# A change to a kernel

A Trainium2 kernel in raw Bass. Each change is traced through the code before it is run; then its result is given, and at the end why.

## The inputs

From the reference program:

~~~python
kernel_name = 'mk_decoder_preln_d2_seqx_r8_d2a8e2'
~~~

The reference program's inputs, by name, type and shape:

~~~text
x: float32 [16, 128, 128]
ctx_512: float32 [16, 120, 64]
L0_attn_W_in: float32 [128, 512]
L0_attn_W_delta: float32 [256, 256]
L0_attn_b_delta: float32 [256]
L0_attn_W_B: float32 [256, 16]
L0_attn_W_C: float32 [256, 16]
L0_attn_A_log: float32 [256, 16]
L0_attn_D_param: float32 [256]
L0_attn_W_out: float32 [256, 128]
L0_xattn_Wq: float32 [128, 128]
L0_xattn_bq: float32 [128]
L0_xattn_Wk: float32 [64, 128]
L0_xattn_bk: float32 [128]
L0_xattn_Wv: float32 [64, 128]
L0_xattn_bv: float32 [128]
L0_ffn_w_router: float32 [128, 8]
L0_ffn_w1: float32 [8, 128, 256]
L0_ffn_w3: float32 [8, 128, 256]
L0_ffn_w2: float32 [8, 256, 128]
L0_ffn_sw1: float32 [128, 256]
L0_ffn_sw3: float32 [128, 256]
L0_ffn_sw2: float32 [256, 128]
L1_attn_omega: float32 [1, 1, 256]
L1_attn_Win: float32 [512, 128]
L1_attn_Wl: float32 [256, 256]
L1_attn_bl: float32 [256]
L1_attn_Wv: float32 [256, 256]
L1_attn_bv: float32 [256]
L1_attn_Wout: float32 [128, 256]
L1_xattn_Wq: float32 [128, 128]
L1_xattn_bq: float32 [128]
L1_xattn_Wk: float32 [64, 128]
L1_xattn_bk: float32 [128]
L1_xattn_Wv: float32 [64, 128]
L1_xattn_bv: float32 [128]
L1_xattn_Wo: float32 [128, 128]
L1_xattn_bo: float32 [128]
L1_ffn_gate_wi: float32 [128, 512]
L1_ffn_gate_bi: float32 [512]
L1_ffn_gate_wo: float32 [512, 128]
L1_ffn_gate_bo: float32 [128]
L1_ffn_exp_wi: float32 [8, 128, 512]
L1_ffn_exp_bi: float32 [8, 512]
L1_ffn_exp_wo: float32 [8, 512, 128]
L1_ffn_exp_bo: float32 [8, 128]
~~~

## The kernel

This version passes the check below. Parts that the changes do not touch are left out, as marked.

~~~python
import numpy as np
import concourse.bass as bass
from concourse import mybir
from contextlib import ExitStack
F32 = mybir.dt.float32
BF16 = mybir.dt.bfloat16
F32R = mybir.dt.float32r
ALU = mybir.AluOpType
ACT = mybir.ActivationFunctionType
AX = mybir.AxisListType
P = 128
B, T, D = 16, 128, 128
N = B * T
GB = 4
NG = B // GB
GT = GB * T
DI = 256
HI = DI // P
NS = 16
LK, DC = 120, 64
E = 8
# ... lines 22 to 25 left out
NH, DK = 16, 8
HQ = 4
EPS = 1e-5
SELU_L = 1.0507009873554805
# ... lines 30 to 33 left out
def decoder_program(nc, a, out):
    with ExitStack() as ctx:
# ... lines 36 to 40 left out
        X = sb("X", [P, B, D])
        LN = sb("LN", [P, 2, N])
        xn = LN[:, 0, :].rearrange("p (b d) -> p b d", b=B)
        xnT = LN[:, 1, :]
        stats = sb("stats", [P, B, 6])
        mv = sb("mv", [P, B, 2])
        rstd = sb("rstd", [P, B])
        mhalf = sb("mhalf", [P, B])
        ident = sb("ident", [P, P])
        ones = sb("ones", [P, P])
        sel = sb("sel", [3 * 32, 32, P], BF16)
        bc3 = sb("bc3", [3 * 32, N], BF16)
# ... lines 53 to 56 left out
        router = sb("router", [P, 6, B, E])
        cw0 = sb("cw0", [P, B, E + 1])
        cw1 = sb("cw1", [P, B, E])
        small = sb("small", [P, 4, B])
        coef = sb("coef", [P, 4, HI])
# ... lines 62 to 86 left out
        xhl = sb("xhl", [P, 2, N], F32R)
        whl = sb("whl", [P, 2, 2, GT], F32R)
        with nc.sbuf_tensor("G", [P, 6, HI, N], F32) as G:
            pass
        qhl = sb("qhl", [P, HI, N], F32R)
        sb("over_G1_to_G4", [P, 4, HI, N])
        kz = sb("kz", [P, 2, 2, HQ * LK], F32R)
# ... lines 94 to 104 stand in the diff
            "w_done", "dots_in", "vl_done", "r_dot", "r_s", "r_r", "r_acc", "r_g", "r_h", "r_lm", "g1_ready", "d_out", "d_res",
            "hq_mm", "hq_ev", "hq_lo", "hk_mm", "hk_ev", "hk_split", "hv_mm", "hv_ev", "bo_mm", "bo_ev", "bo_add", "kz_ready", "vz_ready",
            "hs_mm", "hs_sub", "hs_exp", "hs_inv", "hs_norm", "ht_mm", "ht_ev", "ho_mm", "ho_ev", "hw_mm", "hw_res",
# ... lines 108 to 117 left out
                self.eng.wait_ge(self.s, self.n)
# ... lines 119 to 124 stand in the diff
        gb = lambda g: slice(g * GB, (g + 1) * GB)
        GBUF = lambda i: G[:, i, :, :]
        uT, zT, dT, duT = (GBUF(i) for i in range(4))
        yT = GBUF(4)
        tmpT = GBUF(5)
# ... lines 130 to 134 left out
        kT = G[:, 0, 1, 0:B * LK].rearrange("p (b k) -> p b k", b=B)
        vS = G[:, 1, 0, :].rearrange("p (b d) -> p b d", b=B)
# ... lines 137 to 160 left out
        def bank(i, n=1):
            return ps[:, i:i + n, :]
# ... lines 163 to 169 stand in the diff
            def load(s, pairs):
                for name, src in pairs:
                    sp.dma_start(w[name][:], src).then_inc(S[s], 16)
            load("w_mamba", (("W_in", tiles(a["W_in"])), ("W_delta", half(a["W_delta"])), ("b_delta", a["b_delta"]),
                             ("W_BC", half(a["W_BC"])), ("A_log", half(a["A_log"])), ("D_param", a["D_param"]),
                             ("W_out", half(a["W_out"])), ("omega", a["omega"])))
            load("w_ctx", (("ctxT", a["ctxT"]), ("Wq0", a["Wq0"]), ("bq0", a["bq0"]), ("Wk0", a["Wk0"]),
                           ("Wv0", a["Wv0"]), ("router0", a["router0"])))
            load("w_lru", (("Win1", tiles(a["Win1"])), ("Wl", half(a["Wl"])), ("bl", a["bl"]),
                           ("Wv", half(a["Wv"])), ("bv", a["bv"]), ("Wout1", half(a["Wout1"]))))
            load("w_att", (("Wq1", a["Wq1"]), ("bq1", a["bq1"]), ("Wk1", a["Wk1"]), ("Wv1", a["Wv1"]),
                           ("Wo1", a["Wo1"]), ("bo1", row(a["bo1"]))))
            load("w_gate", (("gate_wi", tiles(a["gate_wi"])), ("gate_bi", a["gate_bi"]),
                            ("gate_wo", half(a["gate_wo"])), ("gate_bo", row(a["gate_bo"])),
                            ("exp_bi", a["exp_bi"]), ("exp_bo", a["exp_bo"])))
# ... lines 185 to 200 left out
            for e in range(E):
                if e >= 2:
                    sp.wait_ge(S["down1"], NG * (e - 1))
                expert1(e % 2, "w_e1b" if e % 2 else "w_e1a", e)
            for g in range(NG):
                sp.wait_ge(S["res1"], NG * (E - 1) + g + 1)
                sp.dma_start(out.rearrange("b t d -> t b d")[:, gb(g), :], X[:, gb(g), :]).then_inc(S["out_sent"], 16)
            sp.wait_ge(S["out_sent"], 16 * NG)
        @block.gpsimd
# ... lines 210 to 222 stand in the diff
                part = sel[32 * k:32 * k + 32, :, :]
                step(gp.affine_select(out=part, in_=part, compare_op=ALU.not_equal, fill=1.0, base=0,
                                      pattern=[[-1, 32], [0, P]], channel_multiplier=1))
# ... lines 226 to 228 left out
            step(gp.affine_select(out=tri[:], in_=tri[:], compare_op=ALU.is_gt, fill=0.0, base=0,
                                  pattern=[[1, E], [-1, E]], channel_multiplier=0))
            for r in range(P // 32):
                part = hmask[32 * r:32 * r + 32, :]
                step(gp.affine_select(out=part, in_=part, compare_op=ALU.is_ge, fill=0.0, base=0,
# ... lines 234 to 246 stand in the diff
                    i, j = g * NS + n, n % 2
                    pool.wait_ge(S["b_copied"], i + 1)
                    if i >= 2:
                        pool.wait_ge(S["scanned"], i - 1)
                    gp.tensor_tensor(
                        dBu[:, j, :].rearrange("p (h n) -> p h n", h=HI), duT[:, :, gcols(g)],
                        Bsb[:, j:j + 1, :].broadcast_to([P, HI, GT]), ALU.mult).then_inc(S["drive"], 1)
# ... lines 254 to 306 left out
            for b in range(B):
# ... lines 308 to 315 left out
                for q in range(2):
                    hh = slice(8 * q, 8 * q + 8)
# ... lines 318 to 323 stand in the diff
            split(N_GATE, w["gate_wi"][:].rearrange("p m n -> p (m n)"))
            def split_e1(e):
                pool.wait_ge(S["w_e1b" if e % 2 else "w_e1a"], 32 * (e // 2 + 1))
                if e >= 2:
                    pool.wait_ge(S["up1_mm"], M1 * NG * (e - 1))
# ... lines 329 to 335 stand in the diff
        def _(act):
            sc = nc.scalar
            step = Chain(act, S["act_step"])
# ... lines 339 to 350 stand in the diff
                    act.wait_ge(S["in_mm"], 4 * g + m + 1)
                    dst = uT if m < HI else zT
                    sc.activation(dst[:, m % HI, gcols(g)], bank(4 + m)[:, 0, :], ACT.Silu).then_inc(S["in_silu"], 1)
            for g in range(NG):
                for m in range(HI):
# ... lines 356 to 364 stand in the diff
                    act.wait_ge(S["drive"], i - 1)
                sc.copy(Bsb[:, i % 2, :], bank(4)[:, 0, :]).then_inc(S["b_copied"], 1)
            b_copy(0)
            for g in range(NG):
                act.wait_ge(S["dl_done"], 2 * g + 1)
                for n in range(NS):
# ... lines 371 to 373 left out
                    if i >= 2:
                        act.wait_ge(S["scanned"], i - 1)
                    for m in range(HI):
                        sc.activation(
# ... lines 378 to 390 stand in the diff
                    sc.activation(pr[:, g * GB + b, :], bank(g)[:, 0, b * LK:(b + 1) * LK], ACT.Exp,
                                  bias=small[:, 1, g * GB + b:g * GB + b + 1],
                                  accum_out=small[:, 2, g * GB + b:g * GB + b + 1]).then_inc(S["sc_exp"], 1)
            xnT_copy(2)
            act.wait_ge(S["rt_sub"], 1)
            sc.activation(router[:, 1, :, :], router[:, 0, :, :], ACT.Exp).then_inc(S["rt_exp"], 1)
            for i in range((E + 1) * NG):
                for m in range(M0):
                    k = M0 * i + m
                    act.wait_ge(S["up_mm"], k + 1)
# ... lines 401 to 409 stand in the diff
                for m in range(4):
                    act.wait_ge(S["xz_mm"], 4 * g + m + 1)
                    sc.copy((xi if m < HI else z1)[:, m % HI, gcols(g)], bank(4 + m)[:, 0, :]).then_inc(S["xz_ev"], 1)
# ... lines 413 to 447 left out
            for b in range(-1, B):
                if b >= 1:
                    head_out_copy(b - 1)
                for q in range(2):
# ... lines 452 to 457 left out
                    if b + 1 < B:
# ... lines 459 to 462 left out
                        sc.activation(e1[:, 8 * q:8 * q + 8, :], p1[:, 8 * q:8 * q + 8, :], ACT.Exp,
                                      scale=float(DK) ** -0.5).then_inc(S["hs_exp"], 1)
            head_out_copy(B - 1)
            xnT_copy(5)
            def selu(i, slot, banks, lin_bias, exp_bias, mm_s, act_s):
                for m in range(M1):
                    act.wait_ge(S[mm_s], M1 * i + m + 1)
                    sc.activation(G[:, 0, slot, m * GT:(m + 1) * GT], banks[:, m, :], ACT.Exp, bias=exp_bias[m])
                    sc.activation(G[:, 1, slot, m * GT:(m + 1) * GT], banks[:, m, :], ACT.Relu, bias=lin_bias[m],
                                  scale=SELU_L).then_inc(S[act_s], 1)
# ... lines 473 to 485 left out
        @block.vector
# ... lines 487 to 508 stand in the diff
                step(v.tensor_tensor(pair[:, 0], vo, vb, ALU.is_equal))
                step(v.tensor_tensor(pair[:, 1], vo, vb, ALU.is_gt))
                tb = tri[:].unsqueeze(1).broadcast_to([P, B, E, E])
                step(v.tensor_tensor(pair[:, 0], pair[:, 0], tb, ALU.mult))
                step(v.tensor_tensor(pair[:, 0], pair[:, 0], pair[:, 1], ALU.add))
                step(v.tensor_reduce(router[:, 2], pair[:, 0], AX.X, ALU.add))
                step(v.tensor_scalar(router[:, 3], router[:, 2], 1.5, None, ALU.is_lt))
                step(v.tensor_tensor(router[:, 4], router[:, 3], val, ALU.mult))
# ... lines 517 to 551 stand in the diff
                    dve.wait_ge(S["decay"], HI * i + HI)
                    dve.wait_ge(S["drive"], i + 1)
                    v.tensor_tensor_scan(hst[:, j, :], bank(2 * j, 2).rearrange("p h n -> p (h n)"), dBu[:, j, :], 0.0,
                                         ALU.mult, ALU.add).then_inc(S["scanned"], 1)
                    dve.wait_ge(S["scanned"], i + 1)
                    dve.wait_ge(S["c_bcast"], i + 1)
                    if i >= 2:
                        dve.wait_ge(S["y_acc"], i - 1)
# ... lines 560 to 576 stand in the diff
                                ALU.max, negate=True).then_inc(S["sc_max"], 1)
# ... lines 578 to 600 stand in the diff
                for b in range(GB):
# ... lines 602 to 605 left out
            for i in range((E + 1) * NG + 1):
                if i < (E + 1) * NG:
                    if i >= 2:
                        dve.wait_ge(S["down0"], i - 1)
                    for m in range(M0):
# ... lines 611 to 626 stand in the diff
                    dve.wait_ge(S["v2_mm"], HI * g + m + 1)
                    v.tensor_scalar(vv[:, m, gcols(g)], bank(2 - 2 * m)[:, 0, :], w["bv"][:, m:m + 1], None, ALU.add)\
                        .then_inc(S["v2_ev"], 1)
                dve.wait_ge(S["v2_ev"], HI * (g + 1))
                v.tensor_tensor(sq[:, :, gcols(g)], vv[:, :, gcols(g)], vv[:, :, gcols(g)], ALU.mult).then_inc(S["sq_done"], 1)
# ... lines 632 to 652 left out
            def to_next(t, k):
                src = lamvl.rearrange("p i h (b t) -> p i h b t", b=B)[:, :, :, :, bass.ds(t + 1, 1)]
# ... lines 655 to 678 left out
            for t in range(T - UR + 1, T):
                advance(t, t % UR, last=t == T - 1)
            dve.wait_ge(S["r_h"], T - 1)
# ... lines 682 to 693 stand in the diff
                                       ALU.add, ALU.subtract).then_inc(S["hq_lo"], 1)
            def head_sums(b, q):
# ... lines 696 to 700 left out
                v.reciprocal(small[:, 3, hh], small[:, 2, hh]).then_inc(S["hs_inv"], 1)
            for b in range(B + 2):
                for q in range(2):
                    if q == 0 and 1 <= b <= B:
                        head_sums(b - 1, 1)
                    if b < B:
# ... lines 707 to 716 left out
                        ins.then_inc(S["hs_sub"], 1)
                    if q and b < B:
                        head_sums(b, 0)
                if b >= 2:
                    c = b - 2
                    dve.wait_ge(S["hw_mm"], c + 1)
# ... lines 723 to 730 stand in the diff
            def selu_sum(i, slot, a_s, h_s):
                dve.wait_ge(S[a_s], M1 * (i + 1))
                step(v.tensor_scalar(G[:, 0, slot, :], G[:, 0, slot, :], 1.0, 1.0, ALU.min, ALU.subtract))
                v.scalar_tensor_tensor(G[:, 2, slot, :], G[:, 0, slot, :], SELU_LA, G[:, 1, slot, :], ALU.mult,
                                       ALU.add).then_inc(S[h_s], 1)
# ... lines 736 to 766 left out
            for i in range(E * NG + 1):
# ... lines 768 to 771 left out
                if i >= 1:
                    if i > NG:
                        dve.wait_ge(S["res1"], i - NG)
                    add_expert(i - 1, cw1, (i - 1) // NG, "down1", "res1")
# ... lines 776 to 787 stand in the diff
                        ins = mm(bank(o)[:, 0, b * width:(b + 1) * width], lhs(k, b), rhs(k), start=k == 0, stop=k == ks - 1)
                return ins
            def up(out, n, m, g):
                for k, (i, j) in enumerate(PARTS):
# ... lines 792 to 808 stand in the diff
                        pe.wait_ge(S["dl_relu"], HI * (g - 2) + m + 1)
                    for k in range(HI):
# ... lines 811 to 821 stand in the diff
                   start=True, stop=True).then_inc(S[s], 1)
            def b_ahead(n, g, i):
                pe.wait_ge(S["b_copied"], i + 2)
                broadcast(4, n, g, "b_bcast")
            def c_row(n, g, i):
                pe.wait_ge(S["hc"], i)
                broadcast(5, n + NS, g, "c_bcast")
            def y_sum(i, j, last=False):
                pe.wait_ge(S["hc"], i + 1)
# ... lines 831 to 837 left out
            for g in range(NG):
# ... lines 839 to 852 left out
                y_sum(i0 + NS - 1, 1, last=True)
            for g in range(NG):
# ... lines 855 to 875 stand in the diff
                ins.then_inc(S["sc_mm"], 1)
            for g in range(NG):
                pe.wait_ge(S["sc_exp"], GB * (g + 1))
                pe.wait_ge(S["v_ev"], g + 1)
# ... lines 880 to 882 left out
            for g in range(NG):
                pe.wait_ge(S["pt_ev"], g + 1)
# ... lines 885 to 891 stand in the diff
                    ins = mm(bank(7)[:, 0, b * E:(b + 1) * E], xnT[:, b * T:(b + 1) * T], w["router0"][:], start=True, stop=True)
            ins.then_inc(S["rt_mm"], 1)
            for i in range((E + 1) * NG + 1):
                e, g = divmod(i, NG)
                if i < (E + 1) * NG:
                    if g == 0:
                        pe.wait_ge(S["w_split"], N_E0 + e + 1)
                    if i == 0:
                        pe.wait_ge(S["ln_lo"], 2 * NG)
# ... lines 901 to 907 left out
                if i >= 1:
                    c = i - 1
                    pe.wait_ge(S["hid0"], M0 * (c + 1))
                    if c >= 2:
                        pe.wait_ge(S["res0"], c - 1)
# ... lines 913 to 923 stand in the diff
                    up(bank(4 + m)[:, 0, :], N_WIN1, m, g).then_inc(S["xz_mm"], 1)
            def lam_or_v(g, wt, banks, done, freed):
                for m in range(HI):
# ... lines 927 to 931 left out
                    ins.then_inc(S[done], 1)
# ... lines 933 to 967 left out
            for g in range(NG):
                pe.wait_ge(S["g1_ready"], g + 1)
                down(g, HI, lambda k, b: nb[:, k, (g * GB + b) * T:(g * GB + b + 1) * T], lambda k: w["Wout1"][:, k, :], g)\
                    .then_inc(S["d_out"], 1)
            pe.wait_ge(S["w_att"], 16 * 6)
            for g in range(NG):
# ... lines 974 to 979 stand in the diff
                ins.then_inc(S["hv_mm"], 1)
            pe.wait_ge(S["hv_ev"], 1)
# ... lines 982 to 988 stand in the diff
            def head_scores(b, q):
# ... lines 990 to 1013 left out
            for b in range(B):
                for q in range(2):
# ... lines 1016 to 1023 left out
                    for h in range(8):
                        ins = nc.tensor.transpose(bank(4 + h // 4)[0:LK, 0, (h % 4) * T:(h % 4 + 1) * T], n1[:, 8 * q + h, :], ident[:])
# ... lines 1026 to 1032 stand in the diff
                for b in range(GB):
                    o = bank(4 + g)[:, 0, b * D:(b + 1) * D]
                    for m in range(M1):
                        mm(o, G[:, 2, g % 2, m * GT + b * T:m * GT + (b + 1) * T], w["gate_wo"][:, m, :], start=m == 0, stop=False)
                    ins = mm(o, ones[0:1, :], w["gate_bo"][:], start=False, stop=True)
# ... lines 1038 to 1049 stand in the diff
            pe.wait_ge(S["gl_cw"], 1)
            for g in range(NG):
# ... lines 1052 to 1081 left out
def kernel(**inputs):
# ... lines 1083 to 1103 left out
    for name, src in (("Win1", "Win"), ("Wl", "Wl"), ("Wv", "Wv"), ("Wout1", "Wout")):
# ... lines 1105 to 1116 left out
    res = nc.dram_tensor("out_0_dram", (B, T, D), F32, kind="ExternalOutput").ap()
# ... lines 1118 to 1120 left out
~~~

## The check

Each version is built for the chip and then run in the instruction-level simulator with its race detector on. The run must end, and the outputs must be finite and agree with the reference within bounds. A version can fail by a data race, a semaphore race, a deadlock, NaN or inf, wrong values, a read of memory that it has not written, or a refusal by the build. The simulator fills memory that was never written with NaN and refuses most reads of bytes that still belong to an earlier tile.

## Change 1, to the kernel above

~~~diff
--- before.py
+++ after.py
@@ -94,11 +94,11 @@
         ew1 = R[:, 0, :, :].rearrange("p s (w n) -> p s w n", w=2)
         S = {}
         for name in (
-            "x_in", "w_mamba", "w_ctx", "w_lru", "w_att", "w_gate", "w_e0a", "w_e0b", "w_e1a", "w_e1b", "out_sent",
-            "const", "const_step", "dve_step", "act_step", "pool_step",
+            "x_in0", "x_in1", "x_in2", "x_in3", "w_mamba", "w_ctx", "w_lru", "w_att", "w_gate", "w_e0a", "w_e0b", "w_e1a", "w_e1b", "out_sent",
+            "const", "const_rest", "dve_step", "act_step", "pool_step",
             "ln_stats", "ln_rstd", "ln_xn", "ln_tr", "ln_xnT", "ln_lo", "w_split",
-            "in_mm", "in_silu", "dl_mm", "dl_abs", "dl_relu", "dl_ln", "dl_done", "bc_mm", "bc_split",
-            "diag_ready", "b_bcast", "c_bcast", "decay", "b_copied", "drive", "scanned", "hc", "y_acc", "y_gated", "a_out", "a_res",
+            "in_mm", "in_silu", "dl_mm", "dl_abs", "dl_exp", "dl_relu", "dl_ln", "dl_done", "bc_mm", "bc_split",
+            "diag_ready", "b_bcast", "c_bcast", "decay_0", "decay", "b_copied", "drive", "scanned", "hc", "y_acc", "y_gated", "a_out", "a_res",
             "q_mm", "q_ev", "k_mm", "k_ev", "v_mm", "v_ev", "sc_mm", "sc_max", "sc_exp", "pt_mm", "pt_ev", "pv_mm", "pv_res",
             "rt_mm", "rt_sub", "rt_exp", "rt_cw", "up_mm", "silu0", "hid0", "down0", "res0",
             "xz_mm", "xz_ev", "l_mm", "l_ev", "v2_mm", "v2_ev", "lam_done", "z_silu", "sq_done", "vv_mm", "vv_read", "nb_done",
@@ -119,6 +119,7 @@
         block = ctx.enter_context(nc.Block())
         SPLIT = (0, 2, 3, 5)
         PARTS = ((0, 0), (0, 1), (1, 0))
+        ln_bank = lambda i, g: g + 4 * (i == 5)
         wslot = lambda n: (n + 1) % 2
         N_E0, N_WIN1, N_GATE, N_E1 = 1, E + 2, E + 3, E + 4
         gcols = lambda g: slice(g * GT, (g + 1) * GT)
@@ -163,7 +164,7 @@
         @block.sync
         def _(sp):
             for g in range(NG):
-                sp.dma_start(X[:, gb(g), :], a["x"].rearrange("b t d -> t b d")[:, gb(g), :]).then_inc(S["x_in"], 16)
+                sp.dma_start(X[:, gb(g), :], a["x"].rearrange("b t d -> t b d")[:, gb(g), :]).then_inc(S[f"x_in{g}"], 16)
             half = lambda ap: ap.rearrange("(k p) n -> p k n", p=P)
             row = lambda ap: ap.rearrange("(o n) -> o n", o=1)
             tiles = lambda ap: ap.rearrange("p (m n) -> p m n", n=P)
@@ -210,13 +211,20 @@
         def _(pool):
             step = Chain(pool, S["pool_step"])
             gp = nc.gpsimd
-            def rstd_of_ln(i):
-                pool.wait_ge(S["ln_stats"], i + 1)
-                gp.tensor_tensor(rstd[:], small[:, 0, :], mhalf[:], ALU.pow).then_inc(S["ln_rstd"], 1)
-            gp.memset(mhalf[:], -0.5)
+            def rstd_of_ln(i, groups=range(NG)):
+                for g in groups:
+                    pool.wait_ge(S["ln_stats"], i * NG + g + 1)
+                    gp.tensor_tensor(rstd[:, gb(g)], small[:, 0, gb(g)], mhalf[:, gb(g)], ALU.pow).then_inc(S["ln_rstd"], 1)
+            def split(n, src):
+                step(gp.tensor_copy(whl[:, wslot(n), 0], src))
+                gp.tensor_tensor(whl[:, wslot(n), 1], src, whl[:, wslot(n), 0].bitcast(F32), ALU.subtract).then_inc(S["w_split"], 1)
+            step(gp.memset(mhalf[:], -0.5))
             step(gp.memset(ident[:], 0.0))
-            step(gp.affine_select(out=ident[:], in_=ident[:], compare_op=ALU.not_equal, fill=1.0, base=0,
-                                  pattern=[[-1, P]], channel_multiplier=1))
+            gp.affine_select(out=ident[:], in_=ident[:], compare_op=ALU.not_equal, fill=1.0, base=0,
+                             pattern=[[-1, P]], channel_multiplier=1).then_inc(S["const"], 1)
+            rstd_of_ln(0)
+            pool.wait_ge(S["w_mamba"], 16 * 8)
+            split(0, w["W_in"][:].rearrange("p m n -> p (m n)"))
             gp.memset(ones[:], 1.0)
             step(gp.memset(sel[:], 0.0))
             for k in range(3):
@@ -234,13 +242,7 @@
                                       pattern=[[-DK, HQ]], channel_multiplier=1))
                 step(gp.affine_select(out=part, in_=part, compare_op=ALU.is_ge, fill=0.0, base=DK - 1,
                                       pattern=[[DK, HQ]], channel_multiplier=-1))
-            gp.memset(rstd[:], 0.0).then_inc(S["const"], 1)
-            def split(n, src):
-                step(gp.tensor_copy(whl[:, wslot(n), 0], src))
-                gp.tensor_tensor(whl[:, wslot(n), 1], src, whl[:, wslot(n), 0].bitcast(F32), ALU.subtract).then_inc(S["w_split"], 1)
-            pool.wait_ge(S["w_mamba"], 16 * 8)
-            split(0, w["W_in"][:].rearrange("p m n -> p (m n)"))
-            rstd_of_ln(0)
+            gp.memset(cw1[:], 0.0).then_inc(S["const_rest"], 1)
             for g in range(NG):
                 pool.wait_ge(S["dl_done"], 2 * g + 2)
                 for n in range(NS):
@@ -318,6 +320,8 @@
                     pool.wait_ge(S["hs_inv"], 2 * b + q + 1)
                     if b:
                         pool.wait_ge(S["ht_mm"], 2 * b - 1 + q)
+                    if q == 0 and b % GB == GB - 2 and b > GB:
+                        rstd_of_ln(5, (b // GB - 1,))
                     gp.tensor_tensor(n1[:, hh, :], e1[:, hh, :], small[:, 3, hh].unsqueeze(2).broadcast_to([P, 8, LK]), ALU.mult)\
                         .then_inc(S["hs_norm"], 1)
             pool.wait_ge(S["w_gate"], 16 * 6)
@@ -329,7 +333,7 @@
                 elif e == 1:
                     pool.wait_ge(S["gu_mm"], M1 * NG)
                 split(N_E1 + e, ew1[:, e % 2, 0])
-            rstd_of_ln(5)
+            rstd_of_ln(5, (NG - 1,))
             for e in range(E):
                 split_e1(e)
         @block.scalar
@@ -339,12 +343,16 @@
             def xnT_copy(i):
                 for g in range(NG):
                     act.wait_ge(S["ln_tr"], i * NG + g + 1)
+                    src = bank(ln_bank(i, g))[:, 0, :]
                     if i == 2:
-                        sc.copy(xnT[:, gcols(g)], bank(g)[:, 0, :])
-                    sc.copy((xhl[:, 0] if i in SPLIT else xnT)[:, gcols(g)], bank(g)[:, 0, :]).then_inc(S["ln_xnT"], 1)
+                        sc.copy(xnT[:, gcols(g)], src)
+                    sc.copy((xhl[:, 0] if i in SPLIT else xnT)[:, gcols(g)], src).then_inc(S["ln_xnT"], 1)
             act.wait_ge(S["w_mamba"], 16 * 8)
             step(sc.activation(negA[:].rearrange("p h n -> p (h n)"), w["A_log"][:].rearrange("p h n -> p (h n)"), ACT.Exp))
             step(sc.mul(negA[:].rearrange("p h n -> p (h n)"), negA[:].rearrange("p h n -> p (h n)"), -1.0))
+            step(sc.activation(coef[:, 1, :], w["omega"][:], ACT.Abs))
+            step(sc.activation(coef[:, 1, :], coef[:, 1, :], ACT.Exp, scale=-1.0))
+            sc.activation(coef[:, 1, :], coef[:, 1, :], ACT.Ln, bias=1.0).then_inc(S["omega_ln"], 1)
             xnT_copy(0)
             for g in range(NG):
                 for m in range(4):
@@ -356,9 +364,11 @@
                     act.wait_ge(S["dl_mm"], HI * g + m + 1)
                     sc.activation(tmpT[:, m, gcols(g)], bank(2 * (g % 2) + m)[:, 0, :], ACT.Abs,
                                   bias=w["b_delta"][:, m:m + 1]).then_inc(S["dl_abs"], 1)
-            act.wait_ge(S["dl_abs"], HI * NG)
-            step(sc.activation(tmpT[:], tmpT[:], ACT.Exp, scale=-1.0))
-            sc.activation(tmpT[:], tmpT[:], ACT.Ln, bias=1.0).then_inc(S["dl_ln"], 1)
+                act.wait_ge(S["dl_abs"], HI * (g + 1))
+                sc.activation(tmpT[:, :, gcols(g)], tmpT[:, :, gcols(g)], ACT.Exp, scale=-1.0).then_inc(S["dl_exp"], 1)
+            for g in range(NG):
+                act.wait_ge(S["dl_exp"], g + 1)
+                sc.activation(tmpT[:, :, gcols(g)], tmpT[:, :, gcols(g)], ACT.Ln, bias=1.0).then_inc(S["dl_ln"], 1)
             def b_copy(i):
                 act.wait_ge(S["b_bcast"], i + 1)
                 if i >= 2:
@@ -378,13 +388,17 @@
                             bank(2 * j + m)[:, 0, :].rearrange("p (b t) -> p b t", b=GB)[:, :, 1:T],
                             dT[:, m, gcols(g)].rearrange("p (b t) -> p b t", b=GB)[:, :, 1:T], ACT.Exp,
                             scale=negA[:, m, n:n + 1]).then_inc(S["decay"], 1)
+            act.wait_ge(S["y_gated"], NG)
+            for g in range(NG):
+                act.wait_ge(S["k_mm"], g + 1)
+                sc.copy(kT[:, gb(g), :], bank(4 + g)[:, 0, 0:GB * LK].rearrange("p (b k) -> p b k", b=GB)).then_inc(S["k_ev"], 1)
+            for g in range(NG):
+                act.wait_ge(S["v_mm"], g + 1)
+                sc.copy(vS[0:LK, gb(g), :], bank(4 + g)[0:LK, 0, :].rearrange("p (b d) -> p b d", b=GB)).then_inc(S["v_ev"], 1)
             xnT_copy(1)
             for g in range(NG):
                 act.wait_ge(S["q_mm"], g + 1)
                 sc.activation(qT[:, gcols(g)], bank(4 + g)[:, 0, :], ACT.Identity, bias=w["bq0"][:, 0:1]).then_inc(S["q_ev"], 1)
-            for g in range(NG):
-                act.wait_ge(S["v_mm"], g + 1)
-                sc.copy(vS[0:LK, gb(g), :], bank(4 + g)[0:LK, 0, :].rearrange("p (b d) -> p b d", b=GB)).then_inc(S["v_ev"], 1)
             for g in range(NG):
                 act.wait_ge(S["sc_max"], g + 1)
                 for b in range(GB):
@@ -401,9 +415,6 @@
                     if i >= 2:
                         act.wait_ge(S["hid0"], k + 1 - 2 * M0)
                     sc.activation(sh[:, i % 2, m * GT:(m + 1) * GT], bank(m)[:, 0, :], ACT.Silu).then_inc(S["silu0"], 1)
-            step(sc.activation(coef[:, 1, :], w["omega"][:], ACT.Abs))
-            step(sc.activation(coef[:, 1, :], coef[:, 1, :], ACT.Exp, scale=-1.0))
-            sc.activation(coef[:, 1, :], coef[:, 1, :], ACT.Ln, bias=1.0).then_inc(S["omega_ln"], 1)
             xnT_copy(3)
             act.wait_ge(S["coef_done"], 1)
             def xz_copy(g):
@@ -487,22 +498,33 @@
         def _(dve):
             v = nc.vector
             step = Chain(dve, S["dve_step"])
-            def layer_norm(i):
-                for b in range(B):
-                    v.bn_stats(stats[:, b, :], X[:, b, :]) if b < B - 1 else step(v.bn_stats(stats[:, b, :], X[:, b, :]))
-                for b in range(B):
-                    v.bn_aggr(mv[:, b, :], stats[:, b, :]) if b < B - 1 else step(v.bn_aggr(mv[:, b, :], stats[:, b, :]))
-                v.tensor_scalar(small[:, 0, :], mv[:, :, 1], EPS, None, ALU.add).then_inc(S["ln_stats"], 1)
-                dve.wait_ge(S["ln_rstd"], i + 1)
-                for b in range(B):
+            def ln_stats(i, g):
+                bs = range(g * GB, (g + 1) * GB)
+                for b in bs:
+                    ins = v.bn_stats(stats[:, b, :], X[:, b, :])
+                step(ins)
+                for b in bs:
+                    ins = v.bn_aggr(mv[:, b, :], stats[:, b, :])
+                step(ins)
+                v.tensor_scalar(small[:, 0, gb(g)], mv[:, gb(g), 1], EPS, None, ALU.add).then_inc(S["ln_stats"], 1)
+            def ln_norm(i, g):
+                dve.wait_ge(S["ln_rstd"], i * NG + g + 1)
+                for b in range(g * GB, (g + 1) * GB):
                     ins = v.tensor_scalar(xn[:, b, :], X[:, b, :], mv[:, b, 0:1], rstd[:, b:b + 1], ALU.subtract, ALU.mult)
-                    if b % GB == GB - 1:
-                        ins.then_inc(S["ln_xn"], 1)
-                if i in SPLIT:
-                    for g in range(NG):
-                        dve.wait_ge(S["ln_xnT"], i * NG + g + 1)
-                        v.tensor_tensor(xhl[:, 1, gcols(g)], bank(g)[:, 0, :], xhl[:, 0, gcols(g)].bitcast(F32), ALU.subtract)\
-                            .then_inc(S["ln_lo"], 1)
+                ins.then_inc(S["ln_xn"], 1)
+            def ln_lower(i, g):
+                dve.wait_ge(S["ln_xnT"], i * NG + g + 1)
+                v.tensor_tensor(xhl[:, 1, gcols(g)], bank(ln_bank(i, g))[:, 0, :], xhl[:, 0, gcols(g)].bitcast(F32),
+                                ALU.subtract).then_inc(S["ln_lo"], 1)
+            def layer_norm(i, complete):
+                for g in range(NG + 2):
+                    if g < NG:
+                        complete(g)
+                        ln_stats(i, g)
+                    if 1 <= g <= NG:
+                        ln_norm(i, g - 1)
+                    if g >= 2 and i in SPLIT:
+                        ln_lower(i, g - 2)
             def choose(val, cw):
                 vb = val.unsqueeze(3).broadcast_to([P, B, E, E])
                 vo = val.unsqueeze(2).broadcast_to([P, B, E, E])
@@ -517,35 +539,47 @@
                 step(v.tensor_reduce(small[:, 3, :], router[:, 4], AX.X, ALU.add))
                 step(v.reciprocal(small[:, 1, :], small[:, 3, :]))
                 return v.tensor_tensor(cw, router[:, 4], small[:, 1, :].unsqueeze(2).broadcast_to([P, B, E]), ALU.mult)
-            dve.wait_ge(S["x_in"], 16 * NG)
+            layer_norm(0, lambda g: dve.wait_ge(S[f"x_in{g}"], 16))
+            dve.wait_ge(S["w_mamba"], 16 * 8)
             dve.wait_ge(S["const"], 1)
-            layer_norm(0)
-            dve.wait_ge(S["w_mamba"], 16 * 8)
             for m in range(HI):
                 v.tensor_scalar(diagD[:, m, :], ident[:], w["D_param"][:, m:m + 1], None, ALU.mult).then_inc(S["diag_ready"], 1)
-            for g in range(NG):
+            step(v.tensor_scalar(coef[:, 0, :], w["omega"][:], 0.0, None, ALU.max))
+            dve.wait_ge(S["omega_ln"], 1)
+            step(v.tensor_tensor(coef[:, 3, :], coef[:, 0, :], coef[:, 1, :], ALU.add))
+            v.tensor_scalar(coef[:, 2, :], coef[:, 3, :], -8.0, None, ALU.mult).then_inc(S["coef_done"], 1)
+            def bc_split(g):
+                dve.wait_ge(S["bc_mm"], g + 1)
+                psBC = bank(4 + g)[0:2 * NS, 0, :]
+                rem = yT[0:2 * NS, 0, gcols(g)]
+                mid = yT[0:2 * NS, 1, gcols(g)].bitcast(BF16)[:, 0:GT]
+                step(v.tensor_copy(bc3[0:32, gcols(g)], psBC))
+                step(v.tensor_tensor(rem, psBC, bc3[0:32, gcols(g)], ALU.subtract))
+                step(v.tensor_copy(mid, rem))
+                v.tensor_copy(bc3[32:64, gcols(g)], mid)
+                v.tensor_tensor(bc3[64:96, gcols(g)], rem, mid, ALU.subtract).then_inc(S["bc_split"], 1)
+            def relu_delta(g):
                 for m in range(HI):
                     dve.wait_ge(S["dl_abs"], HI * g + m + 1)
                     v.tensor_scalar(dT[:, m, gcols(g)], bank(2 * (g % 2) + m)[:, 0, :], w["b_delta"][:, m:m + 1], 0.0,
                                     ALU.add, ALU.max).then_inc(S["dl_relu"], 1)
-            dve.wait_ge(S["bc_mm"], NG)
-            psBC = bank(4, 4)[0:2 * NS].rearrange("p g n -> p (g n)")
-            rem = yT[0:2 * NS, 0, :]
-            mid = yT[0:2 * NS, 1, :].bitcast(BF16)[:, 0:N]
-            step(v.tensor_copy(bc3[0:32, :], psBC))
-            step(v.tensor_tensor(rem, psBC, bc3[0:32, :], ALU.subtract))
-            step(v.tensor_copy(mid, rem))
-            v.tensor_copy(bc3[32:64, :], mid)
-            step(v.tensor_tensor(bc3[64:96, :], rem, mid, ALU.subtract))
-            for j in range(4):
-                ins = v.memset(bank(j)[:, 0, :].rearrange("p (b t) -> p b t", b=GB)[:, :, 0:1], 0.0)
-            ins.then_inc(S["bc_split"], 1)
-            dve.wait_ge(S["dl_ln"], 1)
-            dve.wait_ge(S["dl_relu"], HI * NG)
-            for g in range(NG):
+            def delta_and_drive(g):
+                dve.wait_ge(S["dl_ln"], g + 1)
+                dve.wait_ge(S["dl_relu"], HI * (g + 1))
                 v.tensor_tensor(dT[:, :, gcols(g)], dT[:, :, gcols(g)], tmpT[:, :, gcols(g)], ALU.add).then_inc(S["dl_done"], 1)
                 dve.wait_ge(S["dl_done"], 2 * g + 1)
                 v.tensor_tensor(duT[:, :, gcols(g)], dT[:, :, gcols(g)], uT[:, :, gcols(g)], ALU.mult).then_inc(S["dl_done"], 1)
+            bc_split(0)
+            bc_split(1)
+            for g in range(NG):
+                relu_delta(g)
+                if g + 2 < NG:
+                    bc_split(g + 2)
+            dve.wait_ge(S["dl_relu"], HI * NG)
+            for j in range(4):
+                ins = v.memset(bank(j)[:, 0, :].rearrange("p (b t) -> p b t", b=GB)[:, :, 0:1], 0.0)
+            ins.then_inc(S["decay_0"], 1)
+            delta_and_drive(0)
             for g in range(NG):
                 for n in range(NS):
                     i, j = g * NS + n, n % 2
@@ -560,17 +594,18 @@
                     v.tensor_tensor(hC[:, j, :].rearrange("p (h n) -> p h n", h=HI),
                                     hst[:, j, :].rearrange("p (h n) -> p h n", h=HI),
                                     bank(5).broadcast_to([P, HI, GT]), ALU.mult).then_inc(S["hc"], 1)
+                    if n == NS // 2 and g + 1 < NG:
+                        delta_and_drive(g + 1)
                 dve.wait_ge(S["y_acc"], (g + 1) * NS)
                 v.tensor_tensor(yT[:, :, gcols(g)], bank(6, 2), zT[:, :, gcols(g)], ALU.mult).then_inc(S["y_gated"], 1)
-            for g in range(NG):
-                dve.wait_ge(S["a_out"], g + 1)
-                v.tensor_tensor(X[:, gb(g), :], X[:, gb(g), :], bank(g)[:, 0, :].rearrange("p (b d) -> p b d", b=GB),
-                                ALU.add).then_inc(S["a_res"], 1)
-            dve.wait_ge(S["a_res"], NG)
-            layer_norm(1)
-            for g in range(NG):
-                dve.wait_ge(S["k_mm"], g + 1)
-                v.tensor_copy(kT[:, gb(g), :], bank(g)[:, 0, 0:GB * LK].rearrange("p (b k) -> p b k", b=GB)).then_inc(S["k_ev"], 1)
+            def add_out(done, res):
+                def complete(g):
+                    dve.wait_ge(S[done], g + 1)
+                    v.tensor_tensor(X[:, gb(g), :], X[:, gb(g), :], bank(g)[:, 0, :].rearrange("p (b d) -> p b d", b=GB),
+                                    ALU.add).then_inc(S[res], 1)
+                    dve.wait_ge(S[res], g + 1)
+                return complete
+            layer_norm(1, add_out("a_out", "a_res"))
             for g in range(NG):
                 dve.wait_ge(S["sc_mm"], g + 1)
                 v.tensor_reduce(small[:, 1, gb(g)], bank(g)[:, 0, 0:GB * LK].rearrange("p (b k) -> p b k", b=GB), AX.X,
@@ -578,23 +613,25 @@
             for g in range(NG):
                 dve.wait_ge(S["pt_mm"], g + 1)
                 v.tensor_copy(prT[0:LK, gb(g), :], bank(4 + g)[0:LK, 0, :].rearrange("p (b q) -> p b q", b=GB)).then_inc(S["pt_ev"], 1)
-            dve.wait_ge(S["sc_exp"], B)
-            step(v.reciprocal(small[:, 3, :], small[:, 2, :]))
-            for g in range(NG):
+            def add_attended(g):
+                dve.wait_ge(S["sc_exp"], GB * (g + 1))
+                step(v.reciprocal(small[:, 3, gb(g)], small[:, 2, gb(g)]))
                 dve.wait_ge(S["pv_mm"], g + 1)
                 for b in range(GB):
                     bi = g * GB + b
                     v.scalar_tensor_tensor(X[:, bi, :], bank(g)[:, 0, b * D:(b + 1) * D], small[:, 3, bi:bi + 1], X[:, bi, :],
                                            ALU.mult, ALU.add).then_inc(S["pv_res"], 1)
-            dve.wait_ge(S["pv_res"], B)
-            layer_norm(2)
-            dve.wait_ge(S["rt_mm"], 1)
-            lg = bank(7)[:, 0, 0:B * E].rearrange("p (b e) -> p b e", b=B)
-            step(v.tensor_reduce(small[:, 1, :], lg, AX.X, ALU.max))
-            v.tensor_tensor(router[:, 0], lg, small[:, 1, :].unsqueeze(2).broadcast_to([P, B, E]), ALU.subtract).then_inc(S["rt_sub"], 1)
-            dve.wait_ge(S["rt_exp"], 1)
-            choose(router[:, 1], cw0[:, :, 0:E]).then_inc(S["rt_cw"], 1)
-            dve.wait_ge(S["rt_cw"], 1)
+                dve.wait_ge(S["pv_res"], GB * (g + 1))
+            layer_norm(2, add_attended)
+            def choose_experts():
+                dve.wait_ge(S["rt_mm"], 1)
+                lg = bank(7)[:, 0, 0:B * E].rearrange("p (b e) -> p b e", b=B)
+                step(v.tensor_reduce(small[:, 1, :], lg, AX.X, ALU.max))
+                v.tensor_tensor(router[:, 0], lg, small[:, 1, :].unsqueeze(2).broadcast_to([P, B, E]), ALU.subtract)\
+                    .then_inc(S["rt_sub"], 1)
+                dve.wait_ge(S["rt_exp"], 1)
+                choose(router[:, 1], cw0[:, :, 0:E]).then_inc(S["rt_cw"], 1)
+                dve.wait_ge(S["rt_cw"], 1)
             def add_expert(i, cw, e, dn, rs):
                 g = i % NG
                 dve.wait_ge(S[dn], i + 1)
@@ -611,16 +648,21 @@
                         dve.wait_ge(S["silu0"], M0 * i + m + 1)
                         v.tensor_tensor(hidr[:, i % 2, m * GT:(m + 1) * GT], sh[:, i % 2, m * GT:(m + 1) * GT],
                                         bank(2 + m)[:, 0, :], ALU.mult).then_inc(S["hid0"], 1)
+                    if i == 0:
+                        choose_experts()
                 if i >= 1:
                     if i > NG:
                         dve.wait_ge(S["res0"], i - NG)
                     add_expert(i - 1, cw0, (i - 1) // NG, "down0", "res0")
-            dve.wait_ge(S["res0"], (E + 1) * NG)
-            layer_norm(3)
-            step(v.tensor_scalar(coef[:, 0, :], w["omega"][:], 0.0, None, ALU.max))
-            dve.wait_ge(S["omega_ln"], 1)
-            step(v.tensor_tensor(coef[:, 3, :], coef[:, 0, :], coef[:, 1, :], ALU.add))
-            v.tensor_scalar(coef[:, 2, :], coef[:, 3, :], -8.0, None, ALU.mult).then_inc(S["coef_done"], 1)
+                if i > E * NG:
+                    g = i - 1 - E * NG
+                    dve.wait_ge(S["res0"], i)
+                    ln_stats(3, g)
+                    if g:
+                        ln_norm(3, g - 1)
+            ln_norm(3, NG - 1)
+            for g in range(NG):
+                ln_lower(3, g)
             tok = lambda buf, g: buf[:, :, gcols(g)].rearrange("p h (b t) -> p h b t", b=GB)
             def v_and_square(g):
                 for m in range(HI):
@@ -682,12 +724,7 @@
             dve.wait_ge(S["z_silu"], HI)
             for g in range(NG):
                 v.tensor_tensor(nb[:, :, gcols(g)], xi[:, :, gcols(g)], z1[:, :, gcols(g)], ALU.mult).then_inc(S["g1_ready"], 1)
-            for g in range(NG):
-                dve.wait_ge(S["d_out"], g + 1)
-                v.tensor_tensor(X[:, gb(g), :], X[:, gb(g), :], bank(g)[:, 0, :].rearrange("p (b d) -> p b d", b=GB),
-                                ALU.add).then_inc(S["d_res"], 1)
-            dve.wait_ge(S["d_res"], NG)
-            layer_norm(4)
+            layer_norm(4, add_out("d_out", "d_res"))
             for g in range(NG):
                 dve.wait_ge(S["hq_ev"], g + 1)
                 v.scalar_tensor_tensor(qhl[:, 1, gcols(g)], bank(4 + g)[:, 0, :], w["bq1"][:, 0:1], qhl[:, 0, gcols(g)].bitcast(F32),
@@ -723,8 +760,15 @@
                     if c == 0:
                         dve.wait_ge(S["bo_add"], 1)
                     v.tensor_tensor(X[:, c, :], X[:, c, :], bank(7)[:, 0, 0:P], ALU.add).then_inc(S["hw_res"], 1)
-            dve.wait_ge(S["hw_res"], B)
-            layer_norm(5)
+                    if c % GB == GB - 1:
+                        dve.wait_ge(S["hw_res"], c + 1)
+                        ln_stats(5, c // GB)
+                    elif c % GB == GB - 2 and c > GB:
+                        ln_norm(5, c // GB - 1)
+            for g in range(NG - 1):
+                ln_lower(5, g)
+            ln_norm(5, NG - 1)
+            ln_lower(5, NG - 1)
             dve.wait_ge(S["w_gate"], 16 * 6)
             v.tensor_scalar(ebs[:, 0, :], w["gate_bi"][:], SELU_L, None, ALU.mult)
             v.tensor_scalar(ebs[:, 1:, :], w["exp_bi"][:], SELU_L, None, ALU.mult).then_inc(S["coef_sp"], 1)
@@ -776,12 +820,11 @@
         @block.tensor
         def _(pe):
             mm = nc.tensor.matmul
-            def transpose_xn(i):
-                for g in range(NG):
-                    pe.wait_ge(S["ln_xn"], i * NG + g + 1)
-                    for b in range(GB):
-                        ins = nc.tensor.transpose(bank(g)[:, 0, b * T:(b + 1) * T], xn[:, g * GB + b, :], ident[:])
-                    ins.then_inc(S["ln_tr"], 1)
+            def transpose_xn(i, g):
+                pe.wait_ge(S["ln_xn"], i * NG + g + 1)
+                for b in range(GB):
+                    ins = nc.tensor.transpose(bank(ln_bank(i, g))[:, 0, b * T:(b + 1) * T], xn[:, g * GB + b, :], ident[:])
+                ins.then_inc(S["ln_tr"], 1)
             def down(i, ks, lhs, rhs, o, width=D):
                 for b in range(GB):
                     for k in range(ks):
@@ -792,17 +835,24 @@
                     ins = mm(out, whl[:, wslot(n), i, m * P:(m + 1) * P], xhl[:, j, gcols(g)], start=k == 0, stop=k == 2)
                 return ins
             pe.wait_ge(S["const"], 1)
-            transpose_xn(0)
+            transpose_xn(0, 0)
             pe.wait_ge(S["w_mamba"], 16 * 8)
-            pe.wait_ge(S["w_split"], 1)
-            for g in range(NG):
+            for g in range(NG):
+                if g + 1 < NG:
+                    transpose_xn(0, g + 1)
+                pe.wait_ge(S["w_split"], 1)
                 pe.wait_ge(S["ln_lo"], g + 1)
                 for m in range(4):
                     if g:
                         pe.wait_ge(S["in_silu"], 4 * g - 3 + m)
                     up(bank(4 + m)[:, 0, :], 0, m, g).then_inc(S["in_mm"], 1)
             for g in range(NG):
-                pe.wait_ge(S["in_silu"], 4 * g + 4)
+                pe.wait_ge(S["in_silu"], 4 * (NG - 1) + g + 1)
+                pe.wait_ge(S["in_silu"], 4 * g + HI)
+                for k in range(HI):
+                    ins = mm(bank(4 + g)[0:2 * NS, 0, :], w["W_BC"][:, k, :], uT[:, k, gcols(g)], start=k == 0, stop=k == HI - 1)
+                ins.then_inc(S["bc_mm"], 1)
+            for g in range(NG):
                 for m in range(HI):
                     if g >= 2:
                         pe.wait_ge(S["dl_abs"], HI * (g - 2) + m + 1)
@@ -811,11 +861,8 @@
                         ins = mm(bank(2 * (g % 2) + m)[:, 0, :], w["W_delta"][:, k, m * P:(m + 1) * P], uT[:, k, gcols(g)],
                                  start=k == 0, stop=k == HI - 1)
                     ins.then_inc(S["dl_mm"], 1)
-            for g in range(NG):
-                for k in range(HI):
-                    ins = mm(bank(4 + g)[0:2 * NS, 0, :], w["W_BC"][:, k, :], uT[:, k, gcols(g)], start=k == 0, stop=k == HI - 1)
-                ins.then_inc(S["bc_mm"], 1)
-            pe.wait_ge(S["bc_split"], 1)
+            pe.wait_ge(S["const_rest"], 1)
+            pe.wait_ge(S["bc_split"], NG)
             pe.wait_ge(S["diag_ready"], HI)
             def broadcast(bank_i, r, g, s):
                 mm(bank(bank_i)[:, 0, :], sel[:, r, :], bc3[:, gcols(g)],
@@ -855,21 +902,24 @@
                 pe.wait_ge(S["y_gated"], NG)
                 down(g, HI, lambda k, b: yT[:, k, (g * GB + b) * T:(g * GB + b + 1) * T], lambda k: w["W_out"][:, k, :], g)\
                     .then_inc(S["a_out"], 1)
-            transpose_xn(1)
             pe.wait_ge(S["w_ctx"], 16 * 6)
             for g in range(NG):
-                pe.wait_ge(S["ln_xnT"], NG + g + 1)
-                mm(bank(4 + g)[:, 0, :], w["Wq0"][:], xnT[:, gcols(g)], start=True, stop=True).then_inc(S["q_mm"], 1)
-            for g in range(NG):
-                mm(bank(g)[:, 0, 0:GB * LK], w["Wk0"][:], w["ctxT"][:, gb(g), :].rearrange("p b k -> p (b k)"),
+                mm(bank(4 + g)[:, 0, 0:GB * LK], w["Wk0"][:], w["ctxT"][:, gb(g), :].rearrange("p b k -> p (b k)"),
                    start=True, stop=True).then_inc(S["k_mm"], 1)
             for g in range(NG):
-                pe.wait_ge(S["q_ev"], g + 1)
+                pe.wait_ge(S["k_ev"], g + 1)
                 for b in range(GB):
                     ins = mm(bank(4 + g)[0:LK, 0, b * D:(b + 1) * D], w["ctxT"][:, g * GB + b, :], w["Wv0"][:], start=True, stop=True)
                 ins.then_inc(S["v_mm"], 1)
-            for g in range(NG):
-                pe.wait_ge(S["k_ev"], g + 1)
+            for g in range(NG + 1):
+                if g < NG:
+                    transpose_xn(1, g)
+                if g:
+                    pe.wait_ge(S["v_ev"], g)
+                    pe.wait_ge(S["ln_xnT"], NG + g)
+                    mm(bank(3 + g)[:, 0, :], w["Wq0"][:], xnT[:, gcols(g - 1)], start=True, stop=True).then_inc(S["q_mm"], 1)
+            for g in range(NG):
+                pe.wait_ge(S["q_ev"], g + 1)
                 for b in range(GB):
                     bi = g * GB + b
                     ins = mm(bank(g)[:, 0, b * LK:(b + 1) * LK], qT[:, bi * T:(bi + 1) * T], kT[:, bi, :], start=True, stop=True)
@@ -885,7 +935,8 @@
                 for b in range(GB):
                     ins = mm(bank(g)[:, 0, b * D:(b + 1) * D], prT[0:LK, g * GB + b, :], vS[0:LK, g * GB + b, :], start=True, stop=True)
                 ins.then_inc(S["pv_mm"], 1)
-            transpose_xn(2)
+            for g in range(NG):
+                transpose_xn(2, g)
             for g in range(NG):
                 pe.wait_ge(S["ln_xnT"], 2 * NG + g + 1)
                 for b in range(g * GB, (g + 1) * GB):
@@ -913,11 +964,14 @@
                     sl = (c // NG) % 2
                     down(c, M0, lambda k, b: hidr[:, c % 2, k * GT + b * T:k * GT + (b + 1) * T],
                          lambda k: ew0[:, sl, 2, k * D:(k + 1) * D], 4 + c % 2).then_inc(S["down0"], 1)
-            transpose_xn(3)
+            for g in range(NG):
+                transpose_xn(3, g)
             pe.wait_ge(S["w_lru"], 16 * 6)
             pe.wait_ge(S["w_split"], N_WIN1 + 1)
             def xz(g):
                 pe.wait_ge(S["ln_lo"], 2 * NG + g + 1)
+                if g == 0:
+                    pe.wait_ge(S["res0"], (E + 1) * NG)
                 for m in range(4):
                     if g:
                         pe.wait_ge(S["xz_ev"], 4 * g - 3 + m)
@@ -974,6 +1028,7 @@
                 mm(bank(4 + g)[:, 0, 0:GB * LK], w["Wk1"][:], w["ctxT"][:, gb(g), :].rearrange("p b k -> p (b k)"),
                    start=True, stop=True).then_inc(S["hk_mm"], 1)
             for g in range(NG):
+                transpose_xn(4, g)
                 pe.wait_ge(S["hk_ev"], g + 1)
                 for b in range(GB):
                     ins = mm(bank(4 + g)[0:LK, 0, b * D:(b + 1) * D], w["ctxT"][:, g * GB + b, :], w["Wv1"][:], start=True, stop=True)
@@ -982,7 +1037,6 @@
             mm(bank(4)[:, 0, 0:P], ones[0:1, :], w["bo1"][:], start=True, stop=True).then_inc(S["bo_mm"], 1)
             pe.wait_ge(S["hv_ev"], NG)
             pe.wait_ge(S["bo_ev"], 1)
-            transpose_xn(4)
             for g in range(NG):
                 pe.wait_ge(S["ln_xnT"], 4 * NG + g + 1)
                 mm(bank(4 + g)[:, 0, :], w["Wq1"][:], xnT[:, gcols(g)], start=True, stop=True).then_inc(S["hq_mm"], 1)
@@ -1026,7 +1080,8 @@
                     ins.then_inc(S["ht_mm"], 1)
             head_values(B - 1)
             head_out(B - 1)
-            transpose_xn(5)
+            for g in range(NG - 1):
+                transpose_xn(5, g)
             pe.wait_ge(S["w_gate"], 16 * 6)
             def logits(g):
                 pe.wait_ge(S["g_hid"], g + 1)
@@ -1038,12 +1093,15 @@
                 ins.then_inc(S["gl_mm"], 1)
             pe.wait_ge(S["w_split"], N_GATE + 1)
             for g in range(NG):
+                pe.wait_ge(S["ln_lo"], 3 * NG + g + 1)
                 if g == 0:
-                    pe.wait_ge(S["ln_lo"], 4 * NG)
+                    pe.wait_ge(S["hs_sub"], 2 * B)
                 for m in range(M1):
                     if g:
                         pe.wait_ge(S["g_act"], M1 * (g - 1) + m + 1)
                     up(bank(m)[:, 0, :], N_GATE, m, g).then_inc(S["gu_mm"], 1)
+                if g == 0:
+                    transpose_xn(5, NG - 1)
                 if g:
                     logits(g - 1)
             logits(NG - 1)
~~~

### Trace

1. Hunks in order.
- Names: `x_in` becomes `x_in0..3`; `const_rest`, `dl_exp`, `decay_0` are new.
- `ln_bank` maps LN 5 to banks 4..7, other LNs to 0..3.
- Sync: one semaphore per x load.
- GpSimd: `rstd_of_ln` per group; `ident` and `split(0)` early; `rstd` memset gone, `cw1` memset new; LN 5 groups 1 and 2 served inside the head loop.
- ACT: `omega` work early; softplus per group; K and V evacuation on ACT from banks 4..7, before `xnT_copy(1)`.
- DVE: LN in `ln_stats`/`ln_norm`/`ln_lower`; `bc_split` and `delta_and_drive` per group; residual adds as `complete`; `choose_experts` moved inside the expert loop; LN 3 inside that loop; LN 5 inside the head loop.
- PE: transposes per group; `bc_mm` before `dl_mm`; K and V before LN 1; new waits on `res0` and `hs_sub`.

2. x loads. DVE waits `x_in{g}` for 16, the full increment of the only DMA on that semaphore. The Trainium skill says only the full 16 means the data landed, and asks for one semaphore per transfer in flight; this has it. Closed.

3. Start constants. Does `rstd_of_ln(0)` read `mhalf` unwritten? `step(gp.memset(mhalf[:], -0.5))` waits for it. `rstd` is written by the pow itself, group by group, before `ln_norm` waits `ln_rstd >= i * NG + g + 1`. PE takes `const` (1) before transposing with `ident`; DVE takes it before `diagD`. `sel` is covered by PE's `const_rest` wait before the broadcasts.

4. LN statistics reuse. `small[:, 0, gb(g)]` of the next LN is written after DVE passed `ln_rstd` for the same group, so GpSimd has read it. GpSimd rewrites `rstd` only after a later `ln_stats`, which follows the norm that read it on DVE's FIFO. Counts for LN 0: 1..4; LN 2: 9..12; LN 5: 21..24. These match on both sides.

5. `bc_mm` in banks 4..7. For g=0 PE waits `in_silu >= 13`, which is m=0 of group 3, the last reader of bank 4; g=3 waits 16, the last reader of bank 7. `uT` of group g needs 4g+2, also met. Does `dl_mm` lose its `in_silu` wait? The 16 of g=3 precedes it on PE. Banks 0..3 were freed by `ln_lo` 1..4. Closed.

6. Softplus. Abs, Exp and Ln each have their own wait: `dl_abs >= HI * (g + 1)`, `dl_exp >= g + 1`, `dl_ln >= g + 1`. DVE runs split 0, split 1, relu 0, split 2, relu 1, split 3, relu 2, relu 3; PE has all four `bc_mm` issued first, and `dl_mm` of g=2 needs only `dl_relu` of g=0. No cycle. Nobody printed waits on `decay_0`: is the zero memset of column 0 ordered with the scan? ACT's decay waits `dl_done >= 1`, which DVE raises after the memsets in its FIFO, and the scan waits `decay`. Ordered.

7. `delta_and_drive(g + 1)` at n=8 of group g touches only columns of g+1, while ACT and GpSimd read columns of g. Whether a scan buffer shares bytes with `tmpT` stands in lines left out. It raises `dl_done` to 2g+4 and needs only `dl_ln`, which ACT finished before any decay. No cycle.

8. K and V. ACT writes `kT` over `uT` and `vS` over `zT` after `y_gated >= 4`, so y sums and gating are done. Bank 4+g: `k_mm`, `k_ev`, `v_mm`, `v_ev`, then `q_mm` into `bank(3 + g)` for g=1..4 after `v_ev >= g`. `sc_mm` in bank g waits `q_ev`, which on ACT follows every `xnT_copy(1)`. Closed.

9. LN 2. `add_attended(g)` waits `sc_exp >= 4(g+1)` and `pv_mm >= g+1`; bank g is transposed into only after `ln_xn`, which follows DVE's read. Closed.

10. The router. Previously DVE ran `rt_mm` wait, `rt_sub`, `rt_exp` wait and `choose` before the expert loop. Now `choose_experts` is only defined there, and its one call is `if i == 0: choose_experts()`, after the m loop of i=0. That loop begins with `dve.wait_ge(S["silu0"], M0 * i + m + 1)`, so at i=0, m=0 DVE waits `silu0 >= 1`. Can ACT give that first? ACT's lines between its hunks are unchanged and in this order: `xnT_copy(2)`, `act.wait_ge(S["rt_sub"], 1)`, the Exp raising `rt_exp`, then `for i in range((E + 1) * NG):` whose activation raises `silu0`.

11. By hand: ACT finishes `xnT_copy(2)` (`ln_xnT` = 12) and stops at `rt_sub >= 1` with `rt_sub` = 0. DVE finishes `ln_lower(2, 3)` (`ln_lo` = 8) and stops at `silu0 >= 1` with `silu0` = 0. PE writes `rt_mm`, then the i=0 ups; neither raises the two semaphores. The only printed increment of `rt_sub` is inside `choose_experts`, behind DVE's stop; the only one of `silu0` is in ACT's loop, behind ACT's stop. Could another line raise `rt_sub`? The removed block held its earlier increment, and the new text holds one copy. Each engine runs its own stream in order, so neither gets past its wait. The cycle has two waits and no way out, on every schedule.

12. Later places, briefly. LN 3: `ln_stats(3, g)` at i=33+g waits `res0 >= i`, and `transpose_xn(3, g)` comes after the last `down`, which waited `hid0` for all groups, so banks 0..3 are free; `xz` waits `res0` for banks 4 and 5. LN 5: bank 4 to 7 reads by `ln_lower` agree with `ln_bank`, and PE's gate ups wait `hs_sub >= 2 * B`. Nothing here is met before step 11.

13. Weighing: no fault was found ahead of the router, where aliases in lines left out are the only open point. The circular wait of ACT on `rt_sub` and DVE on `silu0` is certain and depends on no timing. The forecast is a hang at the start of the expert loop.

Verdict before the run: it deadlocks (chance of passing: 3 in 100).

### Result

The version deadlocked.

~~~text
DeadlockException: Deadlock detected!
simulate(): machine quiescent with 50 timeline(s) still parked — deadlock:
  core 0 I-214: parked on SemWait { wait: SyncWait { sync_type: semaphore, id: 133, ant_name: Some("dl_done"), wait_mode: sem_ge_imm, wait_value: Some(2), wait_reg: None }, receive_overhead_ns: 8 }
  core 0 I-2623: parked on SemWait { wait: SyncWait { sync_type: semaphore, id: 123, ant_name: Some("ln_xnT"), wait_mode: sem_ge_imm, wait_value: Some(4), wait_reg: None }, receive_overhead_ns: 7 }
  core 0 I-5358: parked on SemWait { wait: SyncWait { sync_type: semaphore, id: 127, ant_name: Some("in_silu"), wait_mode: sem_ge_imm, wait_value: Some(1), wait_reg: None }, receive_overhead_ns: 29 }
~~~

## Trying a fix

The message parks a wait for `dl_done` >= 2 (GpSimd's drive loop), one for `ln_xnT` >= 4 (DVE, `ln_lower(0, 3)`) and one for `in_silu` >= 1 (PE, g=1, m=0: 4*1-3+0). The other parked timelines are cut. ACT runs all of `xnT_copy(0)` before its first `in_silu`, so it needs `ln_tr` = 4. PE has issued transposes 0, 1 and 2; the changed loop places `transpose_xn(0, g + 1)` for group 3 at g=2, behind the parked wait. So `ln_tr` and `ln_xnT` stop at 3. A repair must issue all four transposes before any `in_silu` wait; PE is the place, since banks 0..3 are separate and ACT stays as it is. The same slip stands at `choose_experts`, as step 11 found; its call goes ahead of the `silu0` waits, the order known to work.

~~~diff
--- before.py
+++ after.py
@@ -645,10 +645,10 @@
                     if i >= 2:
                         dve.wait_ge(S["down0"], i - 1)
+                    if i == 0:
+                        choose_experts()
                     for m in range(M0):
                         dve.wait_ge(S["silu0"], M0 * i + m + 1)
                         v.tensor_tensor(hidr[:, i % 2, m * GT:(m + 1) * GT], sh[:, i % 2, m * GT:(m + 1) * GT],
                                         bank(2 + m)[:, 0, :], ALU.mult).then_inc(S["hid0"], 1)
-                    if i == 0:
-                        choose_experts()
                 if i >= 1:
                     if i > NG:
@@ -836,9 +836,8 @@
                 return ins
             pe.wait_ge(S["const"], 1)
-            transpose_xn(0, 0)
+            for g in range(NG):
+                transpose_xn(0, g)
             pe.wait_ge(S["w_mamba"], 16 * 8)
             for g in range(NG):
-                if g + 1 < NG:
-                    transpose_xn(0, g + 1)
                 pe.wait_ge(S["w_split"], 1)
                 pe.wait_ge(S["ln_lo"], g + 1)
~~~

The four transposes need only `const` and `ln_xn`, which DVE raises without waiting for `in_silu`, so `ln_tr` reaches 4 and ACT moves on. At i=0 DVE raises `rt_sub` before it waits for `silu0`, which frees ACT. No count or bank changes. The remaining risk is a fault that the two hangs hid: a left-out alias of `tmpT`, `xn` or the scan buffers with the regrouped work, or the `decay_0` ordering. A pass is more likely than not. Chance of passing: 66 in 100.

The patched version passed the check.

The run shows that with the four early transposes and the early router call together neither hang occurs; it tested neither hunk alone, so the router hang rests on the code and on no message, and no chip ran it. The patch cures the cycles but gives up overlap: projections wait for every group's transpose, and `choose_experts` precedes DVE's expert multiplies again. "A repair must issue all four transposes before any `in_silu` wait" is false: ACT could copy by group between its activations. ACT's `rt_sub` wait could likewise move behind the i=0 activations.

## Why change 1 failed

The rule is from the code plus the Trainium skill's overview: each engine has its own instruction stream and they meet only through semaphores, so a wait never ends when its increment stands behind another engine's wait, and that wait needs an increment that this engine issues only after its own wait. Before the change `transpose_xn(0)` issued every group ahead of the projections. The router obeys the same rule; its earlier place ahead of the expert loop protected it. A chip would hang too (not run).

The trace in hindsight. The outcome was reached by a wrong cause: steps 10 and 11 decided it on `rt_sub` against `silu0`, while the run stopped at the first projection. That router cycle does stand in the code, behind the first hang; the patched version does not have it.

Step 13, "no fault was found ahead of the router", overlooks the cycle at the projection, and its "a hang at the start of the expert loop" is false.

Step 11's "ACT finishes `xnT_copy(2)` (`ln_xnT` = 12)" was never reached. Step 5 opens after the projection, and no step runs the new PE loop against ACT. Step 1's "LN 5 groups 1 and 2 served inside the head loop" is also false: `rstd_of_ln(5, (b // GB - 1,))` runs at b = 6, 10 and 14, which serves groups 0, 1 and 2; this has no part in the hang. Step 7 leaves buffer aliasing to left-out lines; the failing run stopped before it, and the patched version passed with those lines unchanged.

To carry over. When one engine's batch is interleaved with a later stage, as PE's transposes are here with the projections, run the consumer's loop beside it: a consumer that still takes the whole batch first can block the stage that the remaining items stand behind.
